# A change to a kernel

A Trainium2 kernel in raw Bass. Each change is traced through the code before it is run; then its result is given, and at the end why.

## The inputs

From the reference program:

~~~python
kernel_name = 'mk_seq_postln_d2_jaxref_r8_2346e7'
~~~

The reference program's inputs, by name, type and shape:

~~~text
L0_attn_x: float32 [4, 512, 128]
L0_attn_A_log: float32 [1, 1, 64]
L0_attn_Dmat: float32 [64, 128]
L0_attn_W_in: float32 [256, 128]
L0_attn_b_in: float32 [256]
L0_attn_W_xp: float32 [64, 128]
L0_attn_b_xp: float32 [64]
L0_attn_W_out: float32 [128, 128]
L0_attn_b_out: float32 [128]
L0_attn_gamma: float32 [128]
L0_attn_beta: float32 [128]
L0_ffn_gate_w: float32 [64, 128]
L0_ffn_gate_bias: float32 [64]
L0_ffn_Wg: float32 [64, 88, 128]
L0_ffn_Wu: float32 [64, 88, 128]
L0_ffn_Wd: float32 [64, 128, 88]
L0_ffn_Sg: float32 [176, 128]
L0_ffn_Su: float32 [176, 128]
L0_ffn_Sd: float32 [128, 176]
L1_attn_Wq: float32 [128, 128]
L1_attn_bq: float32 [128]
L1_attn_Wk: float32 [128, 128]
L1_attn_bk: float32 [128]
L1_attn_Wv: float32 [128, 128]
L1_attn_bv: float32 [128]
L1_attn_Wo: float32 [128, 128]
L1_attn_bo: float32 [128]
L1_ffn_k0: bool [256, 512]
L1_ffn_k1: bool [512, 512]
L1_ffn_k2: bool [512, 128]
L1_ffn_s0: float32 []
L1_ffn_s1: float32 []
L1_ffn_s2: float32 []
~~~

## The kernel

This version passes the check below. Parts that the changes do not touch are left out, as marked.

~~~python
from contextlib import ExitStack
import concourse.bass as bass
from concourse import mybir
P = 128
ALU = mybir.AluOpType
ACT = mybir.ActivationFunctionType
F32 = mybir.dt.float32
BF16 = mybir.dt.bfloat16
U8 = mybir.dt.uint8
U32 = mybir.dt.uint32
I32 = mybir.dt.int32
AX_X = mybir.AxisListType.X
EPS = 1e-5
ROUTED_SCALE = 2.5
HEADS = 16
GROUPS = 8
GROUPS_KEPT = 4
TOP_K = 8
def build(nc, x, a_log, dmat, w_in, b_in, w_xp, b_xp, w_out, b_out, gamma, beta,
          gate_w, gate_bias, w_gu, w_d, w_sh, w_shd, w_qkv, b_qk, b_v, w_o, b_o, k0, k1, k2, s012, ident, out):
    B, L, M = x.shape
    T = B * L
    NT = T // P
    TB = L // P
    S = dmat.shape[0]
    E = gate_w.shape[1]
    EG = E // GROUPS
    I2 = w_gu.shape[2]
    I = I2 // 2
    KI = 96
    TILES = (NT * 3 // 8, NT - NT * 3 // 8)
    FIRST = (0, TILES[0])
    BODY = 16
    BLOCKS = [-(-(n * P * TOP_K + E * (P - 1)) // (P * BODY)) * BODY for n in TILES]
    BODIES = [n // BODY for n in BLOCKS]
    NB = sum(BLOCKS)
    NPAIR = NB // 2
    COLS = [-(-n // P) for n in BLOCKS]
    HT = NT // 2
    AHEAD = 8
    HD = M // HEADS
    HG = 4
    GB = HEADS // HG
    NGR = B * GB
    SCALE = float(M) ** -0.5
    TURN_IN, QK_IN, V_IN = {3: 2, 6: 3}, {4: 2, 7: 3}, {5: 2, 8: 3}
    HEAD_GROUPS = 10
    STACKS_AT = (0, 0, 6, 9)
    COMBINED = {-2: (6, 7), 0: (8, 9), 1: (10,), 2: (11,), 3: (12,), 4: (13,), 5: (14, 15)}
    NP = 3
    ND = NP * HD
    KD = NP * ND
    KS = KD + NP
    PARTS = (NP, 2 * NP - 1)
    F = k1.shape[0]
    FC = F // P
    with ExitStack() as ctx:
        def sb(name, shape, dt=F32):
            return ctx.enter_context(nc.sbuf_tensor(name, shape, dt))
        def sem(name):
            return ctx.enter_context(nc.semaphore(name))
        xt = sb("xt", [P, NT, M])
        xT = sb("xT", [P, T])
        tmp = sb("tmp", [P, NT, M])
# ... lines 65 to 96 left out
        before = sb("before", [P, GROUPS, GROUPS])
        keep = sb("keep", [P, NT, E])
        places = sb("places", [P, 3, E * NT], BF16)
        selb, incb, exb = ([places[:, i, E * FIRST[f]:E * (FIRST[f] + TILES[f])].rearrange("p (e t) -> p e t", t=TILES[f])
                            for f in range(2)] for i in range(3))
        keep2 = [sb(f"keep2{f}", [P, E, TILES[f]], BF16) for f in range(2)]
# ... lines 103 to 109 left out
        tab = sb("tab", [1, AHEAD + NB], I32)
        dst = sb("dst", [P, NT, TOP_K])
        idx = sb("idx", [P, NT, TOP_K], U32)
        wk = sb("wk", [P, NT, TOP_K])
        wsum = sb("wsum", [P, TOP_K])
        picked = g1[:].rearrange("p t g a -> p (t g a)").rearrange("p (k e) -> p k e", e=E)
        sg = sb("sg", [P, 2, 2, I])
# ... lines 117 to 130 left out
        SH = 2 * HEADS
        half = SH * L // 2
        qst = arena[:, 0:half].bitcast(BF16).rearrange("p (h n) -> p h n", h=SH)
        kst = arena[:, half:2 * half].bitcast(BF16).rearrange("p (h n) -> p h n", h=SH)
        assert 2 * half + 3 * TOP_K * M <= E * (I2 + M)
        xin = big[:, 0].rearrange("p (q j m) -> p q j m", q=4, m=M)
        ob = big[:, 1].rearrange("p (q j m) -> p q j m", q=4, m=M)
        gb = big[:, 2:4].rearrange("p a (s k m) -> p (a s) k m", k=TOP_K, m=M)
        gb2 = arena[:, 2 * half:2 * half + 3 * TOP_K * M].rearrange("p (s k m) -> p s k m", k=TOP_K, m=M)
        late_slot = big[:, 1, T - TOP_K * M:T].rearrange("p (k m) -> p k m", m=M)
        vt = big[:, 0].rearrange("p (i m c) -> p i m c", i=NGR, m=TB)
        ot = big[:, 1].rearrange("p (t m) -> p t m", t=NT)
        otg = big[:, 1].rearrange("p (b m g c) -> p b m g c", b=B, m=TB, g=GB)
        ering = big[:, 2:4].rearrange("p a (s n) -> p (a s) n", n=L)
        kf = arena[:, 2 * half:2 * half + 3 * TOP_K * M].bitcast(BF16)
        w0 = kf[:, 0:F]
        w1 = kf[:, F:F + FC * F].rearrange("p (c n) -> p c n", c=FC)
        w2 = kf[:, F + FC * F:F + FC * F + FC * M].rearrange("p (c n) -> p c n", c=FC)
        mlp = arena[:, 0:2 * half].bitcast(BF16)
        assert 3 * NP * T <= 2 * half * 2 and FC * L == T
        xp = mlp[:, 0:NP * T].rearrange("p (c n) -> p c n", c=NP)
        h1, h2 = (mlp[:, NP * T * a:NP * T * (a + 1)].rearrange("p (c k n) -> p c k n", c=NP, k=FC) for a in (1, 2))
        hid, rest = (big[:, a].rearrange("p (c n) -> p c n", c=FC) for a in (0, 2))
        qf, qr, oT = (t[:].rearrange("p t e -> p (t e)").rearrange("p (o n) -> p o n", o=2) for t in (sc, ra, ch))
        parts = places[:].rearrange("p a n -> p (a n)").rearrange("p (o c n) -> p o c n", o=2, c=NP)
        vs = keep[:].rearrange("p t e -> p (t e)").rearrange("p (k m h c) -> p k m h c", k=2, m=TB, h=HG)
        mx = sb("mx", [P, 2, HG * TB])
        mr = sb("mr", [P, 2, HG * TB])
        mp = sb("mp", [P, 2, P // (HG * TB), HG * TB], BF16)
        zeros = sb("zeros", [P, 4 * M])
        mT = sb("mT", [NP * HG * TB, 2, P], BF16)
        rc = sb("rc", [P, TB, HG])
        def banks_of(f):
            banks = -(-E * TILES[f] // 512)
            return [slice(E // banks * c, E // banks * (c + 1)) for c in range(banks)]
        def back_slot(t):
            n = t - FIRST[1]
            return (late_slot if n % 4 == 3 else gb2[:, n % 4]), g2_in[n % 4], 16 * TOP_K * (n // 4 + 1)
        ps = ctx.enter_context(nc.psum_tensor("ps", [P, 8, 512], F32))
        xd, od = ([nc.dram_tensor(f"{n}{f}", (BLOCKS[f] * P, M), F32, kind="Internal").ap() for f in range(2)] for n in ("xd", "od"))
        scr = [nc.dram_tensor(f"scr{o}", (B, PARTS[o], HD, HEADS, L), BF16, kind="Internal").ap() for o in range(2)]
        one_rows = nc.dram_tensor("one_rows", (NP, HEADS * L), BF16, kind="Internal").ap()
        s_idf = sem("s_idf")
        s_x = [sem(f"s_x{q}") for q in range(B)]
        s_w, s_we, s_wa = sem("s_w"), sem("s_we"), sem("s_wa")
        s_idb, s_const, s_decay = sem("s_idb"), sem("s_const"), sem("s_decay")
        s_st, s_rstd, s_v, s_p, s_xn = sem("s_st"), sem("s_rstd"), sem("s_v"), sem("s_p"), sem("s_xn")
        s_tr, s_trs = sem("s_tr"), sem("s_trs")
        s_xz, s_xzs, s_u, s_h = sem("s_xz"), sem("s_xzs"), sem("s_u"), sem("s_h")
        s_y, s_ys, s_yo, s_xb = sem("s_y"), sem("s_ys"), sem("s_yo"), sem("s_xb")
        s_lg, s_lgs = sem("s_lg"), sem("s_lgs")
        s_zero = [sem(f"s_zero{f}") for f in range(2)]
        s_zeros, s_cum, s_pos, s_idx, s_eid, s_tab = (sem(n) for n in ("s_zeros", "s_cum", "s_pos", "s_idx", "s_eid", "s_tab"))
        ld, stq, g_in = ([sem(f"{n}{r}") for r in range(4)] for n in ("ld", "stq", "g_in"))
        s_sc, g2_in = ([sem(f"{n}{r}") for r in range(k)] for n, k in (("s_sc", 2), ("g2_in", 4)))
        rows_back, comb, s_wk = sem("rows_back"), sem("comb"), sem("s_wk")
        xt_ready, x_copied, s_sh = sem("xt_ready"), sem("x_copied"), sem("s_sh")
        gu_ready, sg_ready, hm_ready = sem("gu_ready"), sem("sg_ready"), sem("hm_ready")
        th_ready, th_copied, d_ready, acc_done = sem("th_ready"), sem("th_copied"), sem("d_ready"), sem("acc_done")
        s_qk, s_qks, s_part = sem("s_qk"), sem("s_qks"), sem("s_part")
        s_pw = [sem(f"s_pw{o}") for o in range(2)]
        s_stk = [sem(f"s_stk{r}") for r in range(2 * GB)]
        s_ones, s_one_rows, s_vv, s_vvs = sem("s_ones"), sem("s_one_rows"), sem("s_vv"), sem("s_vvs")
        stack_ready = sem("stack_ready")
        s1_ready, s1_free, split_done = sem("s1_ready"), sem("s1_free"), sem("split_done")
        mT_ready, mT_copied, max_in = sem("mT_ready"), sem("mT_copied"), sem("max_in")
        s2_ready, exp_ready, pv_done = sem("s2_ready"), sem("exp_ready"), sem("pv_done")
        vs_ready, o_evac, o_turn, o_norm = sem("vs_ready"), sem("o_evac"), sem("o_turn"), sem("o_norm")
        rc_done, s_vs = sem("rc_done"), sem("s_vs")
        s_pr, s_kf, s_f, s_fs, s_out, s_r = sem("s_pr"), sem("s_kf"), sem("s_f"), sem("s_fs"), sem("s_out"), sem("s_r")
        s_fo, s_hid, s_rest, s_mid, s_xp = sem("s_fo"), sem("s_hid"), sem("s_rest"), sem("s_mid"), sem("s_xp")
        block = ctx.enter_context(nc.Block())
        tiled = "b (t p) m -> p (b t) m"
        def write_parts(sp, b):
            for o in range(2):
                sp.wait_ge(s_part, 2 * b + o + 1)
                for c in range(PARTS[o]):
                    sp.dma_start(scr[o][b, c].rearrange("d h n -> h d n"), parts[:, o, c % NP]).then_inc(s_pw[o], 16)
        def load_stack(sp, i):
            b, g = i // GB, i % GB
            hd = HG * (i % (2 * GB))
            for o, stack in enumerate((qst, kst)):
                sp.wait_ge(s_pw[o], 16 * PARTS[o] * (b + 1))
                for a in range(NP):
                    c = o * a
                    sp.dma_start(stack[ND * a:ND * a + ND, hd:hd + HG, :].rearrange("p h n -> p (h n)"),
                                 scr[o][b, c:c + NP, :, HG * g:HG * g + HG].rearrange("c d h n -> (c d) (h n)")).then_inc(s_stk[i % (2 * GB)], 16)
        def stacked(sp, i):
            sp.wait_ge(s_stk[i % (2 * GB)], 16 * 2 * NP * (i // (2 * GB) + 1))
            sp.sem_inc(stack_ready, 1)
        @block.sync
        def _(sp):
            sp.dma_start(idf[:], ident).then_inc(s_idf, 16)
            for q in range(B):
                sp.dma_start(xt[:, TB * q:TB * q + TB, :], x.rearrange(tiled, p=P)[:, TB * q:TB * q + TB, :]).then_inc(s_x[q], 16)
            for dst, src in ((w_in_s[:], w_in), (w_xp_s[:], w_xp), (dmat_s[0:S], dmat), (dmat_s[S:2 * S], dmat),
                             (w_out_s[:], w_out), (gamma_s[:], gamma), (beta_s[:], beta), (b_in_s[:], b_in),
# ... lines 228 to 231 left out
            def clear_rows(f):
                sp.dma_start(xd[f].rearrange("(p b c) m -> p b (c m)", p=P, c=4),
                             zeros[:].unsqueeze(1).broadcast_to([P, BLOCKS[f] // 4, 4 * M])).then_inc(s_zero[f], 16)
# ... lines 235 to 242 left out
                         zeros[I:KI].unsqueeze(1).broadcast_to([KI - I, E // 4, 4 * M])).then_inc(s_we, 16)
            clear_rows(1)
            for dst, src in ((rows[:, 1], b_v.broadcast_to([P, M])), (rows[:, 2], b_o.broadcast_to([P, M])),
                             (w_qkv_s[:], w_qkv), (w_o_s[:], w_o), (b_qk_s[:], b_qk), (s_row[:], s012.broadcast_to([P, 3])),
                             (kb[:], k0.rearrange("(a p) n -> p a n", p=P)), (kb1[:], k1.rearrange("(c p) n -> p c n", p=P)),
                             (kb2[:], k2.rearrange("(c p) n -> p c n", p=P))):
                sp.dma_start(dst, src).then_inc(s_wa, 16)
            sp.wait_ge(s_const, 1)
            sp.dma_start(one_rows.rearrange("c (p n) -> c p n", n=P // 2).rearrange("c p n -> (c p) n").rearrange("(p a) n -> p a n", p=P),
                         onesb[:, 0:P // 2].unsqueeze(1).broadcast_to([P, NP * HEADS * L // (P * (P // 2)), P // 2])).then_inc(s_one_rows, 16)
            for f in range(2):
                sp.wait_ge(s_eid, f + 1)
                for c in range(COLS[f]):
                    at, n = AHEAD + f * BLOCKS[0] + P * c, min(P, BLOCKS[f] - P * c)
                    sp.dma_start(tab[0:1, at:at + n], eid[0:n, f * COLS[0] + c:f * COLS[0] + c + 1]).then_inc(s_tab, 16)
            sp.wait_ge(s_sc[0], 16 * TILES[0] * TOP_K)
            xq, oq = ([a.rearrange("(q j p) m -> p q j m", j=4, p=P) for a in d] for d in (xd, od))
            QUADS = [n // 4 for n in BLOCKS]
            def quads(q, done, src, dst, store):
                for r in range(4):
                    if src is not None:
                        sp.wait_ge(xt_ready, done * 2 + (2 * r + 2))
                        sp.dma_start(xin[:, r], src[:, bass.ds(q + r, 1)].rearrange("p a j m -> p (a j) m")).then_inc(ld[r], 16)
                    sp.wait_ge(acc_done, done * 2 + (2 * r + 4))
                    sp.dma_start(dst[:, bass.ds(store + r, 1)].rearrange("p a j m -> p (a j) m"), ob[:, r]).then_inc(stq[r], 16)
            for r in range(4):
                sp.dma_start(xin[:, r], xq[0][:, r]).then_inc(ld[r], 16)
            with sp.Fori(0, BODIES[0] - 1) as j:
                q = sp.snap(j * 4)
                quads(q + 4, q, xq[0], oq[0], q)
            sp.wait_ge(s_sc[1], 16 * TILES[1] * TOP_K)
            quads(0, QUADS[0] - 4, xq[1], oq[0], QUADS[0] - 4)
            with sp.Fori(0, BODIES[1] - 1) as j:
                q = sp.snap(j * 4)
                quads(q + 4, q + QUADS[0], xq[1], oq[1], q)
            quads(0, QUADS[0] + QUADS[1] - 4, None, oq[1], QUADS[1] - 4)
            sp.wait_ge(d_ready, NT + NPAIR)
            sp.wait_ge(s_one_rows, 16)
            for b in range(2):
                sp.dma_start(qst[KD:KS, HEADS * b:HEADS * b + HEADS].rearrange("p h n -> p (h n)"), one_rows).then_inc(s_ones, 16)
            write_parts(sp, 0)
            for i in range(GB):
                load_stack(sp, i)
            sp.wait_ge(s_ones, 32)
            stacked(sp, 0)
            stacked(sp, 1)
            for i in range(NGR):
# ... lines 290 to 292 left out
                sp.wait_ge(max_in, 16 * (i + 1))
                if i + 2 < NGR and i + 2 != 2 * GB:
                    stacked(sp, i + 2)
                for b in range(1, B):
# ... lines 297 to 304 left out
            for q in range(B):
                sp.wait_ge(s_xn, 4 * B + q + 1)
                sp.dma_start(out.rearrange(tiled, p=P)[:, TB * q:TB * q + TB, :], xt[:, TB * q:TB * q + TB, :]).then_inc(s_out, 16)
            sp.wait_ge(s_out, 16 * B)
            sp.wait_ge(s_we, 16 * 6)
            sp.wait_ge(s_wa, 16 * 9)
        @block.gpsimd
        def _(pool):
            pn = [0]
            def own(ins):
                pn[0] += 1
                ins.then_inc(s_p, 1)
                pool.wait_ge(s_p, pn[0])
            def rstd_of(k):
                pool.wait_ge(s_st, k + 1)
                q = k % B
                r = rstd[:, TB * q:TB * q + TB]
                own(pool.tensor_scalar(r, mv[:, TB * q:TB * q + TB, 1], EPS, None, ALU.add))
                pool.tensor_tensor(r, r, minus_half[:], ALU.pow).then_inc(s_rstd, 1)
            own(pool.memset(minus_half[:], -0.5))
            own(pool.memset(zeros[:], 0.0))
            pool.sem_inc(s_zeros, 1)
            own(pool.memset(mp[:], 0.0))
            own(pool.memset(hm[:], 0.0))
            for q in range(B):
                rstd_of(q)
            own(pool.tensor_tensor(xb[:], xt[:], xt[:], ALU.add))
            pool.wait_ge(s_w, 16 * 15)
            pool.tensor_tensor(xb[:], xb[:], rows[:, 0:1].broadcast_to([P, NT, M]), ALU.add).then_inc(s_xb, 1)
# ... lines 334 to 344 left out
            own(pool.memset(tab[:], 0))
            own(pool.iota(thr[:], [[P, TILES[1]]], base=0, channel_multiplier=0, allow_small_or_imprecise_dtypes=True))
            own(pool.iota(bnum[:], [[P, 2]], base=0, channel_multiplier=1, allow_small_or_imprecise_dtypes=True))
            own(pool.memset(before[:], 1.0))
            own(pool.affine_select(out=before[:], in_=before[:], pattern=[[1, GROUPS], [-1, GROUPS]], compare_op=ALU.is_ge,
                                   fill=0.0, base=-1, channel_multiplier=0))
            pool.sem_inc(s_const, 1)
            for q in range(B, 2 * B):
                rstd_of(q)
            for f in range(2):
                pool.wait_ge(s_zero[f], 16)
                pool.wait_ge(s_idx, f + 1)
                pool.wait_ge(s_xn, B + 2 * f + 2)
                for t in range(FIRST[f], FIRST[f] + TILES[f]):
                    for k in range(TOP_K):
                        pool.indirect_dma_start(out=xd[f], out_offset=bass.IndirectOffsetOnAxis(ap=idx[:, t, k:k + 1], axis=0),
                                                in_=xt[:, t], in_offset=None).then_inc(s_sc[f], 16)
            own(pool.memset(vs, 0.0))
            own(pool.memset(vs[:, :, :, :, HD:HD + 1], 1.0))
            pool.sem_inc(s_vs, 1)
            def bring(f, t, slot, landed):
                for k in range(TOP_K):
                    pool.indirect_dma_start(out=slot[:, k], out_offset=None, in_=od[f],
                                            in_offset=bass.IndirectOffsetOnAxis(ap=idx[:, t, k:k + 1], axis=0)).then_inc(landed, 16)
            for r in range(4):
                pool.wait_ge(stq[r], 16 * BODIES[0])
            for t in range(TILES[0]):
                if t >= 4:
                    pool.wait_ge(comb, TOP_K * (t - 3))
                bring(0, t, gb[:, t % 4], g_in[t % 4])
                pool.wait_ge(g_in[t % 4], 16 * TOP_K * (t // 4 + 1))
                pool.sem_inc(rows_back, 1)
            rstd_of(2 * B)
            for r in range(4):
                pool.wait_ge(stq[r], 16 * sum(BODIES))
            for t in range(FIRST[1], NT):
                n = t - FIRST[1]
                if n == 3:
                    rstd_of(2 * B + 1)
                if n == 7:
                    rstd_of(2 * B + 2)
                if n >= 4:
                    last = [max(ts) for ts in COMBINED.values() if t - 4 in ts][0]
                    pool.wait_ge(comb, TOP_K * (last + 1))
                bring(1, t, *back_slot(t)[:2])
            def qk_parts(b):
                for o in range(2):
                    pool.wait_ge(s_qks, 2 * b + o + 1)
                    own(pool.tensor_tensor(qr[:, o], qf[:, o], parts[:, o, 0], ALU.subtract))
                    own(pool.tensor_copy(parts[:, o, 1], qr[:, o]))
                    pool.tensor_tensor(parts[:, o, 2], qr[:, o], parts[:, o, 1], ALU.subtract).then_inc(s_part, 1)
            rstd_of(2 * B + 3)
            pool.wait_ge(s_wa, 16 * 9)
            pool.wait_ge(comb, TOP_K * NT)
            lower = xbT[:].rearrange("p u a m -> p (u a m)")
            upper = hmT[:].rearrange("p u a m -> p (u a m)")
            own(pool.tensor_scalar(upper, kb[:, 0], 2.0, None, ALU.mult))
            own(pool.tensor_scalar(lower, kb[:, 1], 2.0, None, ALU.mult))
            own(pool.tensor_tensor(w0, upper, lower, ALU.subtract))
            own(pool.tensor_scalar(w1, kb1[:], 2.0, -1.0, ALU.mult, ALU.add))
            own(pool.tensor_scalar(w2, kb2[:], 2.0, -1.0, ALU.mult, ALU.add))
            pool.tensor_scalar(s_row[:, 0:2], s_row[:, 0:2], 2.0, None, ALU.mult).then_inc(s_kf, 1)
            qk_parts(3)
            pool.wait_ge(s_xn, 3 * B)
            pool.tensor_tensor(xb[:], xt[:], rows[:, 2:3].broadcast_to([P, NT, M]), ALU.add).then_inc(s_xb, 1)
            for q in range(3 * B, 5 * B):
                rstd_of(q)
        @block.scalar
        def _(act):
# ... lines 414 to 419 left out
            def turned(k, dst, **how):
                act.wait_ge(s_tr, k + 1)
                act.activation(dst, ps[:, k % B, :], ACT.Identity, **how).then_inc(s_trs, 1)
# ... lines 423 to 434 left out
            for t in range(NT + 2):
# ... lines 436 to 438 left out
                if 1 <= t <= NT:
                    act.wait_ge(th_ready, t)
                    act.activation(hmT[0:KI, (t - 1) % 2], ps[0:KI, 4 + (t - 1) % 2, 0:2 * P].rearrange("p (a i) -> p a i", a=2), ACT.Copy).then_inc(th_copied, 1)
            def act_pair(s, u, earlier=0):
                static = isinstance(s, int)
                if not static or 1 <= s <= NPAIR:
# ... lines 445 to 450 left out
                if not static or 3 <= s:
                    quad, part = (u - 3) // 2 % 4, (u - 3) % 2
                    if part == 0 and (not static or s >= 11):
                        act.wait_ge(stq[quad], 16 * ((s - 3) // 8) if static else earlier * 16 + (32 if u >= 3 else 16))
                    act.wait_ge(d_ready, s + (NT - 2))
                    act.activation(ob[:, quad, 2 * part:2 * part + 2], ps[:, 6 + (u - 3) % 2, 0:2 * M].rearrange("p (a m) -> p a m", a=2),
# ... lines 457 to 466 left out
            def turn_in(b, bank):
                act.wait_ge(s_tr, 2 * B + b + 1)
                act.activation(xT[:, L * b:L * b + L], ps[:, bank, :], ACT.Identity).then_inc(s_trs, 1)
            def qk_in(b, o, bank):
                act.wait_ge(s_qk, 2 * b + o + 1)
                if b >= 1:
                    act.wait_ge(s_part, 2 * (b - 1) + o + 1)
                    act.wait_ge(s_pw[o], 16 * PARTS[o] * b)
                act.activation(parts[:, o, 0], ps[:, bank, :], ACT.Identity, bias=b_qk_s[:, o:o + 1])
                act.activation(qf[:, o], ps[:, bank, :], ACT.Identity, bias=b_qk_s[:, o:o + 1]).then_inc(s_qks, 1)
# ... lines 477 to 481 left out
            def stage_values(i, k):
                act.activation(vs[:, k, :, :, 0:HD], vt[:, bass.ds(i, 1)].rearrange("p a m (h d) -> p (a m) h d", h=HG),
                               ACT.Copy).then_inc(vs_ready, 1)
            def exps(i, mt):
                for h in range(HG):
                    act.wait_ge(s2_ready, HG * TB * i + (HG * mt + h + 1))
                    if h == 0:
                        act.wait_ge(pv_done, TB * i + (mt + 1))
                    act.activation(ering[:, HG * (mt % 2) + h], ps[:, 4 + h % 2, :], ACT.Exp, scale=SCALE).then_inc(exp_ready, 1)
# ... lines 491 to 520 left out
            def mlp_input(b):
                act.wait_ge(s_tr, 4 * B + b + 1)
                act.activation(xp[:, 0, L * b:L * b + L], ps[:, 4 + b, :], ACT.Copy)
                act.activation(xT[:, L * b:L * b + L], ps[:, 4 + b, :], ACT.Copy).then_inc(s_trs, 1)
            def middle(n, dst, c):
                act.wait_ge(s_rest, n + 1)
                act.activation(dst[:, 1, c], rest[:, c], ACT.Copy).then_inc(s_mid, 1)
            def hidden(b, layer):
                dst = (h1, h2)[layer]
                for c in range(FC):
                    n = (2 * b + layer) * FC + c
                    act.wait_ge(s_f, n + 1)
                    if n >= FC:
                        act.wait_ge(s_fs, n - FC + 1)
                    act.activation(dst[:, 0, c], ps[:, c, :], ACT.Relu, scale=s_row[:, layer:layer + 1])
                    act.activation(hid[:, c], ps[:, c, :], ACT.Relu, scale=s_row[:, layer:layer + 1]).then_inc(s_hid, 1)
                    if c >= 1:
                        middle(n - 1, dst, c - 1)
                middle(n, dst, c)
# ... lines 540 to 551 left out
        def _(v):
            vn = [0]
            def own(ins):
                vn[0] += 1
                ins.then_inc(s_v, 1)
                v.wait_ge(s_v, vn[0])
            def stats(src, q):
                for t in range(TB * q, TB * q + TB):
                    ins = v.bn_stats(st[:, t], src[:, t])
                own(ins)
                for t in range(TB * q, TB * q + TB):
                    ins = v.bn_aggr(mv[:, t], st[:, t])
                ins.then_inc(s_st, 1)
            def normalise(dst, src, k):
                q = k % B
                v.wait_ge(s_rstd, k + 1)
                v.wait_ge(s_st, k + 1)
                for t in range(TB * q, TB * q + TB):
                    ins = v.tensor_scalar(dst[:, t], src[:, t], mv[:, t, 0:1], rstd[:, t:t + 1], ALU.subtract, ALU.mult)
                ins.then_inc(s_xn, 1)
# ... lines 572 to 592 left out
            def add_mixer(q):
                v.wait_ge(s_yo, q + 1)
                own(v.tensor_tensor(tmp[:, TB * q:TB * q + TB], ps[:, q].rearrange("p (t m) -> p t m", m=M),
                                    xb[:, TB * q:TB * q + TB], ALU.add))
                stats(tmp, q)
# ... lines 598 to 604 left out
            def shared(t):
                if t < NT:
                    v.wait_ge(sg_ready, t + 1)
                    v.tensor_tensor(hm[:, t % 2, :, 0:I], sg[:, t % 2], ps[:, 2 + t % 2, I2:2 * I2].rearrange("p (a i) -> p a i", a=2),
                                    ALU.mult).then_inc(hm_ready, 1)
                if t >= 2:
                    v.wait_ge(d_ready, t - 1)
                    v.tensor_tensor(xb[:, t - 2], ps[:, 6 + t % 2, 0:M], xt[:, t - 2], ALU.add).then_inc(s_sh, 1)
            def route(f):
                def beside(*steps):
                    if f == 1:
                        for t in steps:
                            shared(t)
# ... lines 618 to 703 left out
                own(ins)
                v.tensor_scalar(idx[:, ts], dst[:, ts], -1.0, None, ALU.add).then_inc(s_idx, 1)
                if f == 0:
                    normalise(xt, tmp, B + 3)
                for c in range(COLS[f]):
# ... lines 709 to 711 left out
                    own(v.tensor_scalar(eid[:, col], eidf[:, col], float(E - 1), None, ALU.min))
                v.sem_inc(s_eid, 1)
            route(0)
            route(1)
            own(v.tensor_tensor(ra[:], ra[:], sc[:], ALU.mult))
            own(v.tensor_reduce(cnt[:], ra[:], AX_X, ALU.add))
            own(v.tensor_scalar(cnt[:], cnt[:], 1e-20, None, ALU.add))
            own(v.reciprocal(cnt[:], cnt[:]))
            own(v.tensor_scalar(cnt[:], cnt[:], ROUTED_SCALE, None, ALU.mult))
            own(v.tensor_tensor(rb[:], ra[:], cnt[:].unsqueeze(2).broadcast_to([P, NT, E]), ALU.mult))
            def weights_of(t, step):
                ts = bass.ds(t, 1)
                if step == 0:
                    v.tensor_tensor(picked, ch[:, ts].broadcast_to([P, TOP_K, E]),
                                    dst[:, ts].rearrange("p t k -> p (t k)").unsqueeze(2).broadcast_to([P, TOP_K, E]), ALU.is_equal).then_inc(s_wk, 1)
                    return
                v.wait_ge(s_wk, t * 4 + step)
                if step == 1:
                    v.tensor_tensor(picked, picked, rb[:, ts].broadcast_to([P, TOP_K, E]), ALU.mult).then_inc(s_wk, 1)
                elif step == 2:
                    v.tensor_reduce(wsum[:], picked, AX_X, ALU.add).then_inc(s_wk, 1)
                else:
                    v.tensor_copy(wk[:, ts].rearrange("p t k -> p (t k)"), wsum[:]).then_inc(s_wk, 1)
            def dve_pair(s, u):
                static = isinstance(s, int)
                if not static or s < NPAIR:
                    v.wait_ge(xt_ready, s + 1)
                    v.tensor_copy(xbT[:, u % 2], ps[:, u % 2, 0:2 * P].rearrange("p (a m) -> p a m", a=2)).then_inc(x_copied, 1)
                if not static or 1 <= s <= NPAIR:
                    v.wait_ge(sg_ready, s + NT)
                    v.tensor_tensor(hm[:, (u - 1) % 2, :, 0:I], sg[:, (u - 1) % 2],
                                    ps[:, 2 + (u - 1) % 2, 0:2 * I2].rearrange("p (a i) -> p a i", a=2)[:, :, I:I2], ALU.mult).then_inc(hm_ready, 1)
            def dve_body(t, s0, back=None):
                for u in range(8):
                    dve_pair(s0 + u, u)
                    if back is not None:
                        add_row(back, u)
                    if u % 2:
                        weights_of(t, u // 2)
            def add_row(t, k):
                if k >= 1:
                    v.wait_ge(comb, t * TOP_K + k)
                ts = bass.ds(t, 1)
                v.scalar_tensor_tensor(out=tmp[:, ts], in0=gb[:, bass.ds(t % 4, 1), k], scalar=wk[:, ts, k], in1=(tmp if k else xb)[:, ts],
                                       op0=ALU.mult, op1=ALU.add).then_inc(comb, 1)
            assert sum(BODIES) == NT
            for t in range(2):
                dve_body(t, 8 * t)
            with v.Fori(0, BODIES[0]) as j:
                dve_body(j + 2, v.snap(j * 8 + 16))
            with v.Fori(0, TILES[0]) as t:
                s0 = v.snap(t * 8 + (8 * BODIES[0] + 16))
                v.wait_ge(rows_back, t + 1)
                dve_body(t + (BODIES[0] + 2), s0, t)
            for t in range(BODIES[0] + 2 + TILES[0], NT):
                dve_body(t, 8 * t)
            stats(tmp, 0)
            dve_pair(NPAIR, 0)
            normalise(xt, tmp, 2 * B)
            def combine(tiles, k):
                for n, t in enumerate(tiles):
                    slot, landed, count = back_slot(t)
                    if k == 0:
                        v.wait_ge(landed, count)
                    else:
                        v.wait_ge(comb, TOP_K * tiles[0] + len(tiles) * (k - 1) + n + 1)
                    v.scalar_tensor_tensor(out=tmp[:, t], in0=slot[:, k], scalar=wk[:, t, k:k + 1],
                                           in1=(tmp if k else xb)[:, t], op0=ALU.mult, op1=ALU.add).then_inc(comb, 1)
                if k == TOP_K - 1:
                    v.wait_ge(comb, TOP_K * (tiles[-1] + 1))
            def qk_parts(b, o):
                v.wait_ge(s_qks, 2 * b + o + 1)
                own(v.tensor_tensor(qr[:, o], qf[:, o], parts[:, o, 0], ALU.subtract))
                own(v.tensor_copy(parts[:, o, 1], qr[:, o]))
                v.tensor_tensor(parts[:, o, 2], qr[:, o], parts[:, o, 1], ALU.subtract).then_inc(s_part, 1)
            def v_in(b, bank):
                v.wait_ge(s_vv, b + 1)
                v.tensor_tensor(vt[:, GB * b:GB * b + GB].rearrange("p g m c -> p m g c"),
                                ps[:, bank].rearrange("p (m g c) -> p m g c", m=TB, g=GB),
                                rows[:, 1:2].rearrange("p a (g c) -> p a g c", g=GB).broadcast_to([P, TB, GB, HG * HD]),
                                ALU.add).then_inc(s_vvs, 1)
# ... lines 793 to 796 left out
            for r in range(4):
                v.wait_ge(stq[r], 16 * sum(BODIES))
            def row_max(i, k, h, a):
                v.wait_ge(s1_ready, 2 * HG * i + (2 * h + a + 1))
                v.tensor_reduce(mx[:, k, TB * h + 2 * a:TB * h + 2 * a + 2], ps[:, 2 * a:2 * a + 2, :], AX_X,
                                ALU.max).then_inc(s1_free, 1)
            def copy_max(i, k):
                v.wait_ge(mT_ready, i + 1)
                if not (isinstance(i, int) and i < 2):
                    v.wait_ge(max_in, 16 * i - 16)
                v.tensor_copy(mT[:, k], ps[0:NP * HG * TB, 7, 0:P // 2].bitcast(BF16)).then_inc(mT_copied, 1)
            def norm_out(i, k, step):
                turnedv = ps[:, 7].rearrange("p (m h c) -> p m h c", m=TB, h=HG)
                if step == 0:
                    v.wait_ge(o_turn, i + 1)
                    v.reciprocal(rc[:], turnedv[:, :, :, HD]).then_inc(rc_done, 1)
                    return
                v.wait_ge(rc_done, i + 1)
                dst = otg[:, bass.ds(i // GB, 1), :, bass.ds(i % GB, 1), :].rearrange("p b m g (h c) -> p (b m) (g h) c", h=HG)
                v.tensor_tensor(dst, turnedv[:, :, :, 0:HD], rc[:].unsqueeze(3).broadcast_to([P, TB, HG, HD]),
                                ALU.mult).then_inc(o_norm, 1)
            def split_max(i, k, step):
                nm, r = mx[:, k], mr[:, k]
                if step == 0:
                    v.wait_ge(s1_free, 2 * HG * i + (2 * HG + 2))
                    if not (isinstance(i, int) and i < 2):
                        v.wait_ge(mT_ready, i - 1)
                    v.scalar_tensor_tensor(out=mp[:, k, 0], in0=nm, scalar=-1.0, in1=zeros[:, 0:HG * TB], op0=ALU.mult, op1=ALU.add).then_inc(s_r, 1)
# ... lines 825 to 827 left out
                elif step == 2:
                    v.wait_ge(s_r, 3 * i + 2)
                    v.tensor_copy(mp[:, k, 1], r).then_inc(s_r, 1)
                else:
                    v.wait_ge(s_r, 3 * i + 3)
                    v.tensor_tensor(mp[:, k, 2], r, mp[:, k, 1], ALU.subtract).then_inc(split_done, 1)
            def dve_group(i, k):
                ahead = not isinstance(i, int) or i + 2 < NGR
                after = not isinstance(i, int) or i + 1 < NGR
                for h in range(HG):
# ... lines 838 to 890 left out
            def add_x(q):
                v.wait_ge(s_pr, q + 1)
                own(v.tensor_tensor(tmp[:, TB * q:TB * q + TB], ps[:, 4 + q].rearrange("p (t m) -> p t m", m=M),
                                    xb[:, TB * q:TB * q + TB], ALU.add))
                stats(tmp, q)
            def mlp_input(q):
                v.wait_ge(s_trs, 4 * B + q + 1)
                cols = slice(L * q, L * q + L)
                own(v.tensor_tensor(qr[:, q % 2], xT[:, cols], xp[:, 0, cols], ALU.subtract))
                own(v.tensor_copy(xp[:, 1, cols], qr[:, q % 2]))
                v.tensor_tensor(xp[:, 2, cols], qr[:, q % 2], xp[:, 1, cols], ALU.subtract).then_inc(s_xp, 1)
            def last_part(n, dst, c):
                v.wait_ge(s_mid, n + 1)
                v.tensor_tensor(dst[:, 2, c], rest[:, c], dst[:, 1, c], ALU.subtract).then_inc(s_fs, 1)
            def hidden(b, layer):
                dst = (h1, h2)[layer]
                for c in range(FC):
                    n = (2 * b + layer) * FC + c
                    v.wait_ge(s_hid, n + 1)
                    v.tensor_tensor(rest[:, c], hid[:, c], dst[:, 0, c], ALU.subtract).then_inc(s_rest, 1)
                    if c >= 1:
                        last_part(n - 1, dst, c - 1)
                last_part(n, dst, c)
            def add_mlp(q):
                v.wait_ge(s_fo, q + 1)
                made = ps[:, 4:4 + TB, 0:M] if q == B - 1 else ps[:, 4 + q].rearrange("p (t m) -> p t m", m=M)
                own(v.scalar_tensor_tensor(out=tmp[:, TB * q:TB * q + TB], in0=made,
                                           scalar=s_row[:, 2:3], in1=xt[:, TB * q:TB * q + TB], op0=ALU.mult, op1=ALU.add))
                stats(tmp, q)
# ... lines 920 to 942 left out
        def _(pe):
            pe.wait_ge(s_idf, 16)
            def turn(k, src):
                if k >= B:
                    pe.wait_ge(s_trs, k - B + 1)
                for t in range(TB):
                    ins = pe.transpose(ps[:, k % B, P * t:P * t + P], src(TB * (k % B) + t), idf[:])
                ins.then_inc(s_tr, 1)
# ... lines 951 to 954 left out
            def to_xz(b, o):
                pe.matmul(ps[:, 4 + b, :], w_in_s[:, M * o:M * o + M], xT[:, L * b:L * b + L], start=True, stop=True).then_inc(s_xz, 1)
# ... lines 957 to 996 left out
            for f in range(2):
# ... lines 998 to 1010 left out
                for c, es in enumerate(banks_of(f)):
# ... lines 1012 to 1014 left out
                    pe.matmul(bank, onesb[:], exb[f].rearrange("p e t -> p (e t)")[:, cols], start=False, stop=True)
                pe.matmul(ps[:, 6 + f, 0:E], onesb[:], incb[f][:, :, TILES[f] - 1], start=True, stop=True).then_inc(s_pos, 1)
            def pe_pair(s, u, expert, load=None):
                static = isinstance(s, int)
                if not static or s < NPAIR:
                    quad, part = u // 2, u % 2
                    if part == 0:
                        pe.wait_ge(ld[quad], 16 * (s // 8) + 16 if static else s // 8 * 16 + 16)
                    for a in range(2):
                        ins = pe.transpose(ps[:, u % 2, P * a:P * a + P], xin[:, quad, 2 * part + a], idf[:])
# ... lines 1025 to 1045 left out
            def pe_pairs(first, s0, pairs):
                ids = {}
                def load_ids(quad, quads=1):
                    _, got = nc.values_load_multi_w_load_instructions(
                        tab[0:1, bass.ds(first + (AHEAD + 4 * quad), 4 * quads)], engines=[mybir.EngineType.PE],
                        min_val=0, max_val=E - 1, skip_runtime_bounds_check_because="the table holds minima with E - 1")
                    for n in range(4 * quads):
                        ids[4 * quad + n] = got[n]
                load_ids(-2, 2)
                for u in range(pairs):
                    later = pairs == 8 and u % 2 == 0
                    pe_pair(s0 + u, u, lambda b: ids[b], (lambda: load_ids(u // 2)) if later else None)
# ... lines 1058 to 1065 left out
            def turn_in(b, bank):
                pe.wait_ge(s_xn, 2 * B + b + 1)
                for t in range(TB):
                    ins = pe.transpose(ps[:, bank, P * t:P * t + P], xt[:, TB * b + t], idf[:])
                ins.then_inc(s_tr, 1)
            def q_or_k(b, o, bank):
                pe.wait_ge(s_trs, 2 * B + b + 1)
                if b >= 1:
                    pe.wait_ge(s_qks, 2 * b + (o if bank == 7 else 0))
                pe.matmul(ps[:, bank, :], w_qkv_s[:, M * o:M * o + M], xT[:, L * b:L * b + L], start=True, stop=True).then_inc(s_qk, 1)
            def v_in(b, bank):
                if b >= 1:
                    pe.wait_ge(s_vvs, b)
                for t in range(TB):
                    ins = pe.matmul(ps[:, bank, P * t:P * t + P], xT[:, L * b + P * t:L * b + P * t + P], w_qkv_s[:, 2 * M:3 * M],
                                    start=True, stop=True)
                ins.then_inc(s_vv, 1)
            def qkv_in(b):
                for o in range(2):
                    q_or_k(b, o, 4 + o)
                v_in(b, 6)
            turn_in(0, 0)
            qkv_in(0)
            def head(i, h):
                if isinstance(i, int):
                    return slice(HG * (i % (2 * GB)) + h, HG * (i % (2 * GB)) + h + 1)
                return bass.ds(i % (2 * GB) * HG + h, 1)
            def flat(ap):
                return ap.rearrange("p a n -> p (a n)")
            def max_scores(i, h, c):
                if c % 2 == 0:
                    pe.wait_ge(s1_free, 2 * HG * i + (2 * h + c // 2 + 1))
                ins = pe.matmul(ps[:, c, :], flat(kst[0:KD, head(i, h), P * c:P * c + P]), flat(qst[0:KD, head(i, h), :]),
                                start=True, stop=True)
                if c % 2:
                    ins.then_inc(s1_ready, 1)
            def scores(i, mt, h):
                if mt == 0 and h == 0:
                    pe.wait_ge(max_in, 16 * i + 16)
                pe.wait_ge(exp_ready, HG * TB * i + (HG * mt + h + 1))
                pe.matmul(ps[:, 4 + h % 2, :], flat(qst[0:KS, head(i, h), P * mt:P * mt + P]), flat(kst[0:KS, head(i, h), :]),
                          start=True, stop=True).then_inc(s2_ready, 1)
            def values(i, k, mt):
                if mt == 0:
                    pe.wait_ge(vs_ready, i + 1)
                    if not isinstance(i, int) or i >= 1:
                        pe.wait_ge(o_evac, i)
                pe.wait_ge(exp_ready, HG * TB * i + (HG * (mt + 1) + 2))
                for h in range(HG):
                    ins = pe.matmul(ps[32 * h:32 * h + 32, 6, :], vs[:, k, mt, h], ering[:, HG * (mt % 2) + h],
                                    start=(mt == 0), stop=(mt == TB - 1))
                ins.then_inc(pv_done, 1)
            def turn_max(i, k):
                pe.wait_ge(split_done, i + 1)
                if not isinstance(i, int) or i >= 3:
                    pe.wait_ge(o_norm, i - 2)
                pe.transpose(ps[:, 7, 0:P // 2].bitcast(BF16), mp[:, k].rearrange("p c n -> p (c n)"), idb[:]).then_inc(mT_ready, 1)
            def turn_out(i, k):
                pe.wait_ge(o_evac, i + 1)
                if isinstance(i, int):
                    bank_back(i + 1)
                if not isinstance(i, int) or i + 2 < NGR:
                    pe.wait_ge(mT_copied, i + 3)
                else:
                    pe.wait_ge(o_norm, i)
                for c in range(TB):
                    ins = pe.transpose(ps[:, 7, P * c:P * c + P], oT[:, k, P * c:P * c + P], idf[:])
                ins.then_inc(o_turn, 1)
# ... lines 1134 to 1157 left out
            def later_sequence(i, step):
                if step == 0 and (i in TURN_IN or i in QK_IN or i in V_IN):
                    pe.wait_ge(mT_copied, i + 2)
                if step == 0 and i in TURN_IN:
                    turn_in(TURN_IN[i], 7)
                if i in QK_IN:
                    q_or_k(QK_IN[i], step, 7)
                if step == 0 and i in V_IN:
                    v_in(V_IN[i], 7)
            def bank_back(i):
                if i in TURN_IN:
                    pe.wait_ge(s_trs, 2 * B + TURN_IN[i] + 1)
                if i in QK_IN:
                    pe.wait_ge(s_qks, 2 * QK_IN[i] + 2)
                if i in V_IN:
                    pe.wait_ge(s_vvs, V_IN[i] + 1)
# ... lines 1174 to 1201 left out
            def out_in(b):
                pe.wait_ge(o_norm, GB * (b + 1))
                turn(3 * B + b, lambda t: ot[:, t])
            def project(b):
                pe.wait_ge(s_trs, 3 * B + b + 1)
                for t in range(TB):
                    ins = pe.matmul(ps[:, 4 + b, P * t:P * t + P], xT[:, L * b + P * t:L * b + P * t + P], w_o_s[:], start=True, stop=True)
                ins.then_inc(s_pr, 1)
# ... lines 1210 to 1215 left out
            def mlp_input(b):
                pe.wait_ge(s_xn, 3 * B + b + 1)
                for t in range(TB):
                    ins = pe.transpose(ps[:, 4 + b, P * t:P * t + P], xt[:, TB * b + t], idf[:])
                ins.then_inc(s_tr, 1)
# ... lines 1221 to 1266 left out
def kernel(**inputs):
# ... lines 1268 to 1292 left out
    args = {k: nc.dram_tensor(k, v.shape, mb.dt.from_np(v.dtype), kind="ExternalInput").ap() for k, v in arrays.items()}
    out = nc.dram_tensor("out", a["L0_attn_x"].shape, mb.dt.float32, kind="ExternalOutput").ap()
# ... lines 1295 to 1297 left out
~~~

## The check

Each version is built for the chip and then run in the instruction-level simulator with its race detector on. The run must end, and the outputs must be finite and agree with the reference within bounds. A version can fail by a data race, a semaphore race, a deadlock, NaN or inf, wrong values, a read of memory that it has not written, or a refusal by the build. The simulator fills memory that was never written with NaN and refuses most reads of bytes that still belong to an earlier tile.

## Change 1, to the kernel above

~~~diff
--- before.py
+++ after.py
@@ -38,6 +38,7 @@
     COLS = [-(-n // P) for n in BLOCKS]
     HT = NT // 2
     AHEAD = 8
+    FLYING = 4
     HD = M // HEADS
     HG = 4
     GB = HEADS // HG
@@ -165,7 +166,7 @@
             return [slice(E // banks * c, E // banks * (c + 1)) for c in range(banks)]
         def back_slot(t):
             n = t - FIRST[1]
-            return (late_slot if n % 4 == 3 else gb2[:, n % 4]), g2_in[n % 4], 16 * TOP_K * (n // 4 + 1)
+            return late_slot if n % 4 == 3 else gb2[:, n % 4]
         ps = ctx.enter_context(nc.psum_tensor("ps", [P, 8, 512], F32))
         xd, od = ([nc.dram_tensor(f"{n}{f}", (BLOCKS[f] * P, M), F32, kind="Internal").ap() for f in range(2)] for n in ("xd", "od"))
         scr = [nc.dram_tensor(f"scr{o}", (B, PARTS[o], HD, HEADS, L), BF16, kind="Internal").ap() for o in range(2)]
@@ -181,8 +182,9 @@
         s_lg, s_lgs = sem("s_lg"), sem("s_lgs")
         s_zero = [sem(f"s_zero{f}") for f in range(2)]
         s_zeros, s_cum, s_pos, s_idx, s_eid, s_tab = (sem(n) for n in ("s_zeros", "s_cum", "s_pos", "s_idx", "s_eid", "s_tab"))
-        ld, stq, g_in = ([sem(f"{n}{r}") for r in range(4)] for n in ("ld", "stq", "g_in"))
-        s_sc, g2_in = ([sem(f"{n}{r}") for r in range(k)] for n, k in (("s_sc", 2), ("g2_in", 4)))
+        ld, stq = ([sem(f"{n}{r}") for r in range(4)] for n in ("ld", "stq"))
+        s_sc = [[sem(f"s_sc{f}{r}") for r in range(FLYING)] for f in range(2)]
+        g_in = [sem(f"g_in{r}") for r in range(FLYING)]
         rows_back, comb, s_wk = sem("rows_back"), sem("comb"), sem("s_wk")
         xt_ready, x_copied, s_sh = sem("xt_ready"), sem("x_copied"), sem("s_sh")
         gu_ready, sg_ready, hm_ready = sem("gu_ready"), sem("sg_ready"), sem("hm_ready")
@@ -255,7 +257,8 @@
                 for c in range(COLS[f]):
                     at, n = AHEAD + f * BLOCKS[0] + P * c, min(P, BLOCKS[f] - P * c)
                     sp.dma_start(tab[0:1, at:at + n], eid[0:n, f * COLS[0] + c:f * COLS[0] + c + 1]).then_inc(s_tab, 16)
-            sp.wait_ge(s_sc[0], 16 * TILES[0] * TOP_K)
+            for r in range(FLYING):
+                sp.wait_ge(s_sc[0][r], 16 * (TILES[0] * TOP_K // FLYING))
             xq, oq = ([a.rearrange("(q j p) m -> p q j m", j=4, p=P) for a in d] for d in (xd, od))
             QUADS = [n // 4 for n in BLOCKS]
             def quads(q, done, src, dst, store):
@@ -270,7 +273,8 @@
             with sp.Fori(0, BODIES[0] - 1) as j:
                 q = sp.snap(j * 4)
                 quads(q + 4, q, xq[0], oq[0], q)
-            sp.wait_ge(s_sc[1], 16 * TILES[1] * TOP_K)
+            for r in range(FLYING):
+                sp.wait_ge(s_sc[1][r], 16 * (TILES[1] * TOP_K // FLYING))
             quads(0, QUADS[0] - 4, xq[1], oq[0], QUADS[0] - 4)
             with sp.Fori(0, BODIES[1] - 1) as j:
                 q = sp.snap(j * 4)
@@ -357,23 +361,34 @@
                 pool.wait_ge(s_xn, B + 2 * f + 2)
                 for t in range(FIRST[f], FIRST[f] + TILES[f]):
                     for k in range(TOP_K):
+                        n = TOP_K * (t - FIRST[f]) + k
+                        if n >= FLYING:
+                            pool.wait_ge(s_sc[f][n % FLYING], 16 * (n // FLYING))
                         pool.indirect_dma_start(out=xd[f], out_offset=bass.IndirectOffsetOnAxis(ap=idx[:, t, k:k + 1], axis=0),
-                                                in_=xt[:, t], in_offset=None).then_inc(s_sc[f], 16)
+                                                in_=xt[:, t], in_offset=None).then_inc(s_sc[f][n % FLYING], 16)
             own(pool.memset(vs, 0.0))
             own(pool.memset(vs[:, :, :, :, HD:HD + 1], 1.0))
             pool.sem_inc(s_vs, 1)
-            def bring(f, t, slot, landed):
+            def bring(f, t, slot):
                 for k in range(TOP_K):
+                    n = TOP_K * t + k
+                    if n >= FLYING:
+                        pool.wait_ge(g_in[n % FLYING], 16 * (n // FLYING))
+                    if k == FLYING - 1 and t != FIRST[f]:
+                        pool.sem_inc(rows_back, 1)
                     pool.indirect_dma_start(out=slot[:, k], out_offset=None, in_=od[f],
-                                            in_offset=bass.IndirectOffsetOnAxis(ap=idx[:, t, k:k + 1], axis=0)).then_inc(landed, 16)
+                                            in_offset=bass.IndirectOffsetOnAxis(ap=idx[:, t, k:k + 1], axis=0)).then_inc(g_in[n % FLYING], 16)
+            def last_landed(f):
+                for r in range(FLYING):
+                    pool.wait_ge(g_in[r], 16 * ((FIRST[f] + TILES[f]) * TOP_K // FLYING))
+                pool.sem_inc(rows_back, 1)
             for r in range(4):
                 pool.wait_ge(stq[r], 16 * BODIES[0])
             for t in range(TILES[0]):
                 if t >= 4:
                     pool.wait_ge(comb, TOP_K * (t - 3))
-                bring(0, t, gb[:, t % 4], g_in[t % 4])
-                pool.wait_ge(g_in[t % 4], 16 * TOP_K * (t // 4 + 1))
-                pool.sem_inc(rows_back, 1)
+                bring(0, t, gb[:, t % 4])
+            last_landed(0)
             rstd_of(2 * B)
             for r in range(4):
                 pool.wait_ge(stq[r], 16 * sum(BODIES))
@@ -386,7 +401,8 @@
                 if n >= 4:
                     last = [max(ts) for ts in COMBINED.values() if t - 4 in ts][0]
                     pool.wait_ge(comb, TOP_K * (last + 1))
-                bring(1, t, *back_slot(t)[:2])
+                bring(1, t, back_slot(t))
+            last_landed(1)
             def qk_parts(b):
                 for o in range(2):
                     pool.wait_ge(s_qks, 2 * b + o + 1)
@@ -770,9 +786,9 @@
             normalise(xt, tmp, 2 * B)
             def combine(tiles, k):
                 for n, t in enumerate(tiles):
-                    slot, landed, count = back_slot(t)
+                    slot = back_slot(t)
                     if k == 0:
-                        v.wait_ge(landed, count)
+                        v.wait_ge(rows_back, t + 1)
                     else:
                         v.wait_ge(comb, TOP_K * tiles[0] + len(tiles) * (k - 1) + n + 1)
                     v.scalar_tensor_tensor(out=tmp[:, t], in0=slot[:, k], scalar=wk[:, t, k:k + 1],
~~~

### Trace

1. The diff, in order.
 - `FLYING = 4` is a new Python constant.
 - `back_slot` returns only the slot, without semaphore and count.
 - `s_sc` becomes 2 x 4 semaphores, `g_in` stays at four, and `g2_in` goes.
 - SP's two waits on `s_sc[f]` become four waits each, on `s_sc[f][r]`.
 - The Pool scatters to `xd[f]` get a wait from the fifth on, and rotate over four semaphores.
 - `bring` gets the same rotation over `g_in`, and a `rows_back` increment at `k == FLYING - 1`.
 - `last_landed(f)` is added after each gather loop. The old per-tile wait and increment go.
 - `combine` waits on `rows_back` in place of `g2_in`.

2. Sizes. The keys of `COMBINED` cover tiles 6 to 15, and `FIRST[1] = NT * 3 // 8`, so NT = 16, `TILES = (6, 10)` and `FIRST = (0, 6)`. The mlp's `ps[:, 4 + b, :]` for B sequences and `HT` agree with B = 4, TB = 4.

3. Semaphore supply. `g2_in` frees four, and `s_sc` grows from two to eight, a net of plus two. The printed declarations come to about 113 afterwards. The Trainium skill gives 256 per NeuronCore, of which some are reserved, so the build likely has room.

4. Scatter waits: can one be met by the wrong DMA? For f = 0, n runs 0 to 47. At n = 4, `s_sc[0][0]` must reach 16, which only DMA 0 has been able to raise. At n = 23, `s_sc[0][3]` must reach 80. The earlier DMAs on it are 3, 7, 11, 15 and 19, five times 16. At n = 47 the wait is 176, for eleven earlier DMAs. Each semaphore therefore carries at most one DMA in flight. The Trainium skill's DMA page warns that two DMAs in flight on one semaphore can fill each other's count, and that only the full 16 means landed. `pool.wait_ge(s_sc[f][n % FLYING], 16 * (n // FLYING))` rules that out.

5. SP's totals. `16 * (6 * 8 // 4)` is 192, twelve DMAs on each of four semaphores. For f = 1 it is `16 * (80 // 4)` = 320, twenty each. Both divide exactly, so all scatters into `xd[f]` have landed before SP loads them. The two values of f have separate semaphores, so a restart of n at 0 for f = 1 is harmless.

6. Can Pool hang in the scatter? Its new waits are on DMAs Pool itself issued earlier, whose inputs were awaited before the loop (`s_zero[f]`, `s_idx`, `s_xn`). Nothing in those DMAs waits for Pool to go on. Closed.

7. Gather counts. In `bring`, n = 8t + k with the global t, so n runs 0 to 127 over both parts. At t = 0, k = 4 the wait is `g_in[0]` at 16. At t = 6, k = 0, n = 48 and the wait is `g_in[0]` at 192, twelve DMAs, which `last_landed(0)` has already awaited: `16 * (6 * 8 // 4)` = 192. At t = 15, k = 7, n = 127, the wait is `g_in[3]` at 496, 31 earlier DMAs. `last_landed(1)` waits for `16 * (16 * 8 // 4)` = 512, 32 each. Again one DMA in flight per semaphore.

8. Does the `rows_back` increment at k = 3 really cover all eight rows of tile t - 1? At tile t the waits for k = 0, 1, 2, 3 ask each of `g_in[0..3]` for 16 * 2t. That is every DMA with index below 8t. The increment stands after the fourth wait and before the fourth gather's issue, so all of tiles 0 to t - 1 have landed. The gathers k = 0 to 2 of tile t write another slot and do not matter here.

9. `rows_back` values. For f = 0 the increments come at t = 1 to 5, values 1 to 5, then `last_landed(0)` gives 6. For f = 1, t = 6 is skipped by `t != FIRST[f]`, t = 7 gives 7, t = 15 gives 15, and `last_landed(1)` gives 16. Tile t is therefore published as value t + 1 throughout. The consumers ask `v.wait_ge(rows_back, t + 1)` in the Fori loop and in `combine`. All increments come from Pool's own in-order `sem_inc`, so no other increment can meet these waits.

10. Publication is now one tile late. Does that make a cycle in the first part? At t = 4 Pool waits for comb 8, tile 0's rows. DVE needs `rows_back` 1, given in `bring` at t = 1. At t = 5 comb 16 needs value 2, given at t = 2. Tiles 3, 4 and 5 are published at t = 4, t = 5 and `last_landed(0)`. `rstd_of(2 * B)`, which needs DVE's `stats(tmp, 0)` after the loop, stands after `last_landed(0)`. No cycle.

11. Second part, the same question. Tile 7 is published in `bring` of t = 8, before `rstd_of(2 * B + 1)` at n = 3 (t = 9). That wait needs statistics of tiles 4 to 7, so the needed rows are out in time. Then t = 10 and 11 ask comb 64 (tiles 6, 7 combined). t = 12 asks comb 80, for which tile 9 must be published. It is, in `bring` of t = 10. t = 14 asks 88 (tile 10, published at t = 11), and t = 15 asks 96 (tile 11, published at t = 12).

12. The two rstd waits also delay publication of tiles 8 and 12. Tile 8 now becomes visible in `bring` of t = 9, after `rstd_of(2 * B + 1)`. Could DVE ask for tile 8 before `stats(tmp, 1)`? Its `combine` for k = 0 over (8, 9) also asks for tile 9, and the unchanged Pool order brings tile 9 only after that rstd. The passing version could then run only with the statistics first. Closed.

13. Tile 12 becomes visible in t = 13, after `rstd_of(2 * B + 2)`, which needs `stats(tmp, 2)` on tiles 8 to 11. Tile 11 is published at t = 12 and combined under key 2, tile 12 under key 3. Whether `stats(tmp, 2)` precedes the first row of tile 12 is set in lines left out. The printed shape points to it: `combine` at `k == TOP_K - 1` waits for the whole tile's comb, a wait that serves a following read of `tmp`, and `TURN_IN` has sequence 2 turned in group 3. No printed line shows the opposite order. Tiles 13, 14 and 15 follow at t = 14, t = 15 and `last_landed(1)`, the last before `rstd_of(2 * B + 3)`.

14. Data order for DVE's reads of `slot[:, k]`: gather DMA, `g_in` at full count, Pool's wait, `sem_inc(rows_back)`, DVE's wait. One transitive chain covers all rows of the tile. For reuse of a slot, the comb waits before `bring` are kept: t = 10 overwrites tile 6's slot after comb 64. `late_slot` (t = 9 and 13) is still behind `stq` at its full count for all bodies.

15. Names. `back_slot(t)` is used with its new single result in both printed places, `bring` takes three arguments at both calls, and no printed line still names `g2_in`. The n inside `bring` is local and does not disturb the loop's n, which is set anew each trip.

16. Weighing. Counts, publication values and data chains agree in every trip taken. The riskiest new access is `combine`'s read of `slot[:, k]` under `v.wait_ge(rows_back, t + 1)`, closed by the four `g_in` waits before `pool.sem_inc(rows_back, 1)` and by `last_landed`. The residual risk is a cycle at tile 12 if the omitted order of `stats(tmp, 2)` were unusual. The forecast is that the version passes.

Verdict before the run: it passes the check (chance of passing: 90 in 100).

### Result

The version passed the check. It also gave the right result on a Trainium2 chip.

## Why change 1 passed

A near version failed with a semaphore race:

~~~text
SemaphoreRace: Pool (I-661) waits for semaphore $148 s_sc0 >= 16, which can be met by Pool (I-652) (incremented it to 16) and also by Pool (I-658) (incremented it to 48): on hardware the wait may pass after either.
~~~

From that version to this one (the hunks that bear on the fault; 7 others are left out):

~~~diff
--- before.py
+++ after.py
@@ -183,6 +183,7 @@
         s_zero = [sem(f"s_zero{f}") for f in range(2)]
         s_zeros, s_cum, s_pos, s_idx, s_eid, s_tab = (sem(n) for n in ("s_zeros", "s_cum", "s_pos", "s_idx", "s_eid", "s_tab"))
-        ld, stq, g_in = ([sem(f"{n}{r}") for r in range(4)] for n in ("ld", "stq", "g_in"))
-        s_sc, g2_in = ([sem(f"{n}{r}") for r in range(k)] for n, k in (("s_sc", 2), ("g2_in", 4)))
+        ld, stq = ([sem(f"{n}{r}") for r in range(4)] for n in ("ld", "stq"))
+        s_sc = [[sem(f"s_sc{f}{r}") for r in range(FLYING)] for f in range(2)]
+        g_in = [sem(f"g_in{r}") for r in range(FLYING)]
         rows_back, comb, s_wk = sem("rows_back"), sem("comb"), sem("s_wk")
         xt_ready, x_copied, s_sh = sem("xt_ready"), sem("x_copied"), sem("s_sh")
@@ -359,18 +362,25 @@
                 for t in range(FIRST[f], FIRST[f] + TILES[f]):
                     for k in range(TOP_K):
-                        ahead = (t - FIRST[f]) * TOP_K + k - IN_FLIGHT
-                        if ahead >= 0:
-                            pool.wait_ge(s_sc[f], 16 * (ahead + 1))
+                        n = TOP_K * (t - FIRST[f]) + k
+                        if n >= FLYING:
+                            pool.wait_ge(s_sc[f][n % FLYING], 16 * (n // FLYING))
                         pool.indirect_dma_start(out=xd[f], out_offset=bass.IndirectOffsetOnAxis(ap=idx[:, t, k:k + 1], axis=0),
-                                                in_=xt[:, t], in_offset=None).then_inc(s_sc[f], 16)
+                                                in_=xt[:, t], in_offset=None).then_inc(s_sc[f][n % FLYING], 16)
             own(pool.memset(vs, 0.0))
             own(pool.memset(vs[:, :, :, :, HD:HD + 1], 1.0))
             pool.sem_inc(s_vs, 1)
-            def bring(f, t, slot, landed, earlier):
+            def bring(f, t, slot):
                 for k in range(TOP_K):
-                    if k >= IN_FLIGHT:
-                        pool.wait_ge(landed, 16 * (earlier + k - IN_FLIGHT + 1))
+                    n = TOP_K * t + k
+                    if n >= FLYING:
+                        pool.wait_ge(g_in[n % FLYING], 16 * (n // FLYING))
+                    if k == FLYING - 1 and t != FIRST[f]:
+                        pool.sem_inc(rows_back, 1)
                     pool.indirect_dma_start(out=slot[:, k], out_offset=None, in_=od[f],
-                                            in_offset=bass.IndirectOffsetOnAxis(ap=idx[:, t, k:k + 1], axis=0)).then_inc(landed, 16)
+                                            in_offset=bass.IndirectOffsetOnAxis(ap=idx[:, t, k:k + 1], axis=0)).then_inc(g_in[n % FLYING], 16)
+            def last_landed(f):
+                for r in range(FLYING):
+                    pool.wait_ge(g_in[r], 16 * ((FIRST[f] + TILES[f]) * TOP_K // FLYING))
+                pool.sem_inc(rows_back, 1)
             for r in range(4):
                 pool.wait_ge(stq[r], 16 * BODIES[0])
~~~

It could most easily have broken where Pool now waits in mid-stream on counts its own gathers and scatters are still raising. `pool.wait_ge(s_sc[f][n % FLYING], 16 * (n // FLYING))` keeps it right: each DMA waits for every earlier DMA on its own semaphore, so at most one is in flight per semaphore and only one increment can complete the count.

The near version shows what this prevents. All its f = 0 scatters shared `s_sc[f]`, with `pool.wait_ge(s_sc[f], 16 * (ahead + 1))`. The value of `IN_FLIGHT` is not printed, but by the message's counts at least three unordered scatters stood before the wait for 16. The message says I-661's `s_sc0 >= 16` can be met by I-652 (to 16) and also by I-658 (to 48); at 16 per DMA these are the first and the third scatter.

The message reports a wait that two different increments can meet; the Trainium skill's DMA page agrees: two in-flight DMAs on one semaphore can fill each other's count, and its advice is one semaphore per in-flight slot. The kernel before the change also put all f = 0 scatters on one semaphore, protected because SP waited only for the total, `16 * TILES[0] * TOP_K`.

The near `bring` had the same pattern on `landed`; the message printed does not concern it. The four waits before `pool.sem_inc(rows_back, 1)`, and `last_landed`, make each published tile complete.

The trace in hindsight. The forecast was right. Steps 4 and 7 decided it: one DMA in flight per semaphore (176 before n = 47, 496 before n = 127). Steps 8 and 9 then tie value t + 1 to a fully landed tile. Recounted: 192 and 320 for SP, 192 and 512 in `last_landed`, 113 semaphores; all hold. Step 2 says the keys of `COMBINED` cover tiles 6 to 15, but it is its values that do, and the sizes drawn from them hold. Step 13 rested on lines left out, and inferred the order of `stats(tmp, 2)` and tile 12; the passing run settles that no deadlock arises there, as does the chip run for the values obtained.

To carry over. When a change adds waits for part of the DMAs still in flight, check that every increment a wait does not count is ordered after that wait or after the increments it counts, as one unfinished DMA per semaphore ensures here; a single wait for the total of a shared semaphore does not carry over to partial counts.
